# A change to a kernel

A Trainium2 kernel in Tile for eight cores. Each change is traced through the code before it is run; then its result is given, and at the end why.

## The inputs

From the reference program:

~~~python
kernel_name = 'mk_audio_tower_d1_tok_audfeat768_r4_790319'
~~~

The reference program's inputs, by name, type and shape, before any split over the cores:

~~~text
x: bfloat16 [64, 125, 192]
L0_tok_W_w: bfloat16 [192, 192]
L0_tok_W_b: bfloat16 [192]
L0_tok_b: bfloat16 [192]
L0_tok_V_w: bfloat16 [1, 192]
L0_tok_V_b: bfloat16 [1]
L0_tok_P_w: bfloat16 [192, 192]
L0_tok_P_b: bfloat16 [192]
L0_attn_w_q: bfloat16 [8, 192, 96]
L0_attn_w_k: bfloat16 [8, 192, 96]
L0_attn_w_v: bfloat16 [8, 192, 96]
L0_attn_w_o: bfloat16 [8, 96, 192]
L0_attn_rel_emb: bfloat16 [8, 199, 96, 1]
L0_ffn_gate_weight: bfloat16 [8, 192]
L0_ffn_gate_bias: bfloat16 [8]
L0_ffn_w1: bfloat16 [8, 128, 192]
L0_ffn_w2: bfloat16 [8, 192, 128]
L0_ffn_w3: bfloat16 [8, 128, 192]
L0_ffn_sw1: bfloat16 [128, 192]
L0_ffn_sw2: bfloat16 [192, 128]
L0_ffn_sw3: bfloat16 [128, 192]
~~~

## The kernel

This version passes the check below.

~~~python
import concourse.bass as bass
from concourse import mybir
from contextlib import ExitStack
BF = mybir.dt.bfloat16
F32 = mybir.dt.float32
HF = mybir.dt.float16
A = mybir.ActivationFunctionType
OP = mybir.AluOpType
X = mybir.AxisListType.X
NB = 8
S = 125
D = 192
H = 8
DH = 96
NP = 61
E = 8
T = NB * NP
HT = T // 2
SCALE = DH ** -0.5
AXES = ("core_a", "core_b", "hbm")
def input_shard_spec():
    spec = {"x": (AXES, None, None)}
    for n in ("L0_attn_w_q", "L0_attn_w_k", "L0_attn_w_v", "L0_attn_w_o", "L0_ffn_w1", "L0_ffn_w2", "L0_ffn_w3"):
        spec[n] = (AXES, None, None)
    return spec
def kernel(tc, ins, outs):
    nc = tc.nc
    V, S_, G, PE = nc.vector, nc.scalar, nc.gpsimd, nc.tensor
    group = [list(range(8))]
    ET = mybir.EngineType
    with ExitStack() as ctx:
        cst = ctx.enter_context(tc.tile_pool(name="cst", bufs=1))
        wrk = ctx.enter_context(tc.tile_pool(name="wrk", bufs=2))
        psp = ctx.enter_context(tc.tile_pool(name="psp", bufs=7, space=bass.MemoryType.PSUM))
        psa = ctx.enter_context(tc.tile_pool(name="psa", bufs=1, space=bass.MemoryType.PSUM))
        drm = ctx.enter_context(tc.tile_pool(name="drm", bufs=1, space=bass.MemoryType.DRAM))
        ctx.enter_context(tc.manual_schedule(engines={ET.PE, ET.Activation, ET.DVE, ET.Pool}))
        def mm():
            return psp.tile([128, 512], F32, name="mm")
        def tp(dt=BF):
            return psp.tile([128, 1024], dt, name="tp", tag="mm")
        def sb(shape, dt, name):
            return cst.tile(shape, dt, name=name)
        xr = sb([125, 2, 4, D], BF, "xr")
        xs = ins["x"].rearrange("b s d -> (b s) d").rearrange("(hf r j) d -> hf r j d", hf=2, j=4)
        wW = sb([96, 2, D], BF, "wW")
        rows = sb([16, D], BF, "rows")
        w3_ = sb([96, 3, 2, DH], BF, "w3_")
        wo = sb([96, D], BF, "wo")
        wP = sb([96, 2, D], BF, "wP")
        w13 = sb([128, 2, 2, D], BF, "w13")
        w2 = sb([96, 2, 2, 128], BF, "w2")
        rel = sb([128, H, DH], BF, "rel")
        gb = sb([128, E], BF, "gb")
        nc.sync.dma_start(out=xr[0:112, 0], in_=xs[0, 0:112])
        nc.scalar.dma_start(out=xr[112:125, 0], in_=xs[0, 112:125])
        nc.sync.dma_start(out=xr[0:112, 1], in_=xs[1, 0:112])
        nc.sync.dma_start(out=rows[8:9, :], in_=ins["L0_tok_W_b"][None, :])
        nc.sync.dma_start(out=rows[9:10, :], in_=ins["L0_tok_b"][None, :])
        nc.sync.dma_start(out=rows[10:11, :], in_=ins["L0_tok_V_w"][:, :])
        nc.sync.dma_start(out=rows[0:8, :], in_=ins["L0_ffn_gate_weight"][:, :])
        nc.sync.dma_start(out=wP[:], in_=ins["L0_tok_P_w"].rearrange("(c p) t -> p c t", c=2))
        nc.scalar.dma_start(out=wW[:], in_=ins["L0_tok_W_w"].rearrange("(c p) t -> p c t", c=2))
        nc.scalar.dma_start(out=xr[112:125, 1], in_=xs[1, 112:125])
        for i, n in enumerate(("L0_attn_w_q", "L0_attn_w_k", "L0_attn_w_v")):
            nc.scalar.dma_start(out=w3_[:, i], in_=ins[n][0].rearrange("(c p) d -> p c d", c=2))
        nc.scalar.dma_start(out=wo[:], in_=ins["L0_attn_w_o"][0])
        nc.sync.dma_start(out=rel[:], in_=ins["L0_attn_rel_emb"][:, 36:164, :, :].rearrange("h r d o -> r h (d o)"))
        for k, (a, b, c) in enumerate((
            (ins["L0_ffn_w1"][0], ins["L0_ffn_w3"][0], ins["L0_ffn_w2"][0]),
            (ins["L0_ffn_sw1"][:, :], ins["L0_ffn_sw3"][:, :], ins["L0_ffn_sw2"][:, :]),
        )):
            nc.sync.dma_start(out=w13[:, k, 0], in_=a)
            nc.sync.dma_start(out=w13[:, k, 1], in_=b)
            nc.sync.dma_start(out=w2[:, k], in_=c.rearrange("(c p) i -> p c i", c=2))
        ident = sb([128, 128], BF, "ident")
        idh = sb([128, 128], HF, "idh")
        maskT = sb([128, S], BF, "maskT")
        mhalf = sb([128, 4], F32, "mhalf")
        xTB = sb([128, 1000], BF, "xTB")
        PTB = sb([128, D], BF, "PTB")
        WTB = sb([128, D], BF, "WTB")
        xP = sb([S, NB, 194], HF, "xP")
        xPl = sb([S, NB, D], HF, "xPl")
        V.memset(ident[:], 0.0)
        wz = sb([128, 512], BF, "wz")
        V.memset(wz[:], 0.0)
        V.memset(WTB[64:128, :], 0.0)
        V.memset(PTB[64:128, :], 0.0)
        V.memset(maskT[:], 0.0)
        V.memset(xTB[64:128, :], 0.0)
        V.memset(xTB[64:65, :], 1.0)
        V.memset(mhalf[:], -0.5)
        V.memset(xP[:, :, 192:194], 1.0)
        G.affine_select(out=ident[:], in_=ident[:], compare_op=OP.not_equal, fill=1.0, base=0,
                        pattern=[[-1, 128]], channel_multiplier=1)
        for q in (0, 64):
            m = maskT[q:q + 64, :]
            G.affine_select(out=m, in_=m, compare_op=OP.is_ge, fill=-1e30, base=0, pattern=[[1, S]], channel_multiplier=-2)
            G.affine_select(out=m, in_=m, compare_op=OP.is_ge, fill=-1e30, base=3, pattern=[[-1, S]], channel_multiplier=2)
        G.dma_start(out=PTB[64:65, :], in_=ins["L0_tok_P_b"][None, :])
        G.dma_start(out=gb[:], in_=ins["L0_ffn_gate_bias"][None, :].to_broadcast([128, E]))
        tA = sb([128, T], HF, "tA")
        tE = sb([128, T], HF, "tE")
        tO = sb([128, T], HF, "tO")
        t2A = sb([128, T], HF, "t2A")
        t2E = sb([128, T], HF, "t2E")
        t2O = sb([128, T], HF, "t2O")
        brev = sb([128, H, NP], HF, "brev")
        sel = sb([128, 128], BF, "sel")
        perm = sb([128, 2, 2, 122], HF, "perm")
        tri = sb([128, E, E], F32, "tri")
        gb2 = sb([128, E], F32, "gb2")
        Pm = [sb([128, H, 64], HF, f"Pm{i}") for i in range(4)]
        def pool_consts_a():
            G.memset(tE[64:128, :], 0.0)
            G.memset(tO[0:64, :], 0.0)
            G.memset(brev[:], 0.0)
            G.memset(sel[:], 0.0)
            for o in (0, 64):
                G.affine_select(out=sel[:, o:o + 61], in_=sel[:, o:o + 61], compare_op=OP.not_equal, fill=1.0,
                                base=-60, pattern=[[1, 61]], channel_multiplier=1)
            for q in Pm:
                G.memset(q[:, :, 61:64], 0.0)
        def pool_consts_b():
            G.memset(t2E[64:128, :], 0.0)
            G.memset(t2O[0:64, :], 0.0)
            G.memset(perm[:], 0.0)
            for i in range(2):
                v = perm[i * 64:i * 64 + 61]
                G.affine_select(out=v, in_=v, compare_op=OP.not_equal, fill=1.0, base=i * 61,
                                pattern=[[122, 2], [-1, 2], [-2, 122]], channel_multiplier=1)
            G.tensor_tensor(gb2[:], gb[:], gb[:], OP.add)
            G.memset(tri[:], 1.0)
            G.affine_select(out=tri[:], in_=tri[:], compare_op=OP.is_gt, fill=0.0, base=0,
                            pattern=[[1, E], [-1, E]], channel_multiplier=0)
        pool_consts_a()
        def fill(n):
            w = psa.tile([128, 512], F32, name="warm", tag="acc")
            for i in range(n):
                PE.matmul(w[:], wz[:, 0:128], wz[:], start=True, stop=True)
        fill(9)
        smT = sb([128, 2, 16], BF, "smT")
        WTA = sb([128, D], BF, "WTA")
        PTA = sb([128, D], BF, "PTA")
        xTA = sb([128, 1000], BF, "xTA")
        def wtrans(src, tA_, tB_):
            t = tp()
            for c in range(2):
                PE.transpose(t[:, c * 96:c * 96 + 96], src[:, c, 0:128], ident[0:96, 0:96])
            for c in range(2):
                PE.transpose(t[0:64, 192 + c * 96:288 + c * 96], src[:, c, 128:192], ident[0:96, 0:96])
            V.tensor_copy(tA_[:], t[:, 0:192])
            V.tensor_copy(tB_[0:64, :], t[0:64, 192:384])
        for hf in range(2):
            ta = tp()
            tb = tp()
            cs_ = slice(hf * 500, hf * 500 + 500)
            for j in range(4):
                PE.transpose(ta[:, j * 126:j * 126 + S], xr[:, hf, j, 0:128], ident[0:S, 0:S])
            for j in range(4):
                PE.transpose(tb[0:64, j * 126:j * 126 + S], xr[:, hf, j, 128:192], ident[0:S, 0:S])
            V.tensor_copy(xTA[:, cs_].rearrange("p (r j) -> p j r", j=4),
                          ta[:, 0:504].rearrange("p (j r) -> p j r", j=4)[:, :, 0:S])
            S_.copy(xTB[0:64, cs_].rearrange("p (r j) -> p j r", j=4),
                    tb[0:64, 0:504].rearrange("p (j r) -> p j r", j=4)[:, :, 0:S])
            if hf == 0:
                wtrans(wW, WTA, WTB)
        t = tp()
        PE.transpose(t[:, 0:11], rows[0:11, 0:128], ident[0:11, 0:11])
        PE.transpose(t[0:64, 16:27], rows[0:11, 128:192], ident[0:11, 0:11])
        PE.transpose(t[64:128, 16:27], rows[0:11, 128:192], ident[0:11, 0:11])
        V.tensor_copy(smT[:, :, 0:11], t[:, 0:32].rearrange("p (a b) -> p a b", a=2)[:, :, 0:11])
        bias = sb([128, 2], F32, "bias")
        V.tensor_tensor(bias[:], smT[:, :, 8], smT[:, :, 9], OP.add)
        ATA = sb([128, 1000], HF, "ATA")
        ATB = sb([128, 500], HF, "ATB")
        for hf in range(2):
            cs_ = slice(hf * 500, hf * 500 + 500)
            p = mm()
            PE.matmul(p[:, 0:500], WTA[:, 0:128], xTA[:, cs_], start=True, stop=False)
            PE.matmul(p[:, 0:500], WTB[:, 0:128], xTB[:, cs_], start=False, stop=True)
            S_.activation(ATA[:, cs_], p[:, 0:500], A.Tanh, bias=bias[:, 0:1])
        pB = mm()
        for w, xx, st in ((WTA, xTA, True), (WTB, xTB, False)):
            for hf in range(2):
                PE.matmul(pB[hf * 64:hf * 64 + 64, 0:500], w[:, 128:192], xx[:, hf * 500:hf * 500 + 500], start=st, stop=not st)
        S_.activation(ATB[:], pB[:, 0:500], A.Tanh, bias=bias[:, 1:2])
        vrep = sb([128, 2, 64], BF, "vrep")
        V.tensor_copy(vrep[:], smT[:, :, 10:11].to_broadcast([128, 2, 64]))
        mineA = sb([128, 576], HF, "mineA")
        mineE = sb([128, 576], BF, "mineE")
        shW = sb([128, 576], BF, "shW")
        qkv = sb([96, 3, D], BF, "qkv")
        attnW = sb([128, H, 576], HF, "attnW")
        moeW = sb([128, E, 576], BF, "moeW")
        cc1 = tc.collective(replica_groups=group, shared_outs=[attnW[:], moeW[:]], sems=2)
        cc = cc1.__enter__()
        t = tp()
        for i in range(3):
            for c in range(2):
                PE.transpose(t[0:96, i * D + c * 96:i * D + c * 96 + 96], w3_[:, i, c, :], ident[0:96, 0:96])
        V.tensor_copy(qkv[:].rearrange("p a b -> p (a b)"), t[0:96, 0:576])
        def headw():
            p = mm()
            PE.matmul(p[:, 0:192], qkv[:, 1, 0:128], qkv[:, 0, :], start=True, stop=True)
            PE.matmul(p[:, 192:384], qkv[:, 2, 0:128], wo[:], start=True, stop=True)
            p2 = mm()
            PE.matmul(p2[0:64, 0:192], qkv[:, 1, 128:192], qkv[:, 0, :], start=True, stop=True)
            PE.matmul(p2[64:128, 0:192], qkv[:, 2, 128:192], wo[:], start=True, stop=True)
            V.tensor_copy(mineA[:, 0:384], p[:, 0:384])
            V.tensor_copy(mineA[:, 384:576], p2[:, 0:192])
            i1 = cc.remote_dma_broadcast_einops(attnW[:], mineA[:], remote_sem=cc.sems[0], repeat="R p f -> S p R f")
            return i1
        def expw(k, dst, eng):
            t = tp()
            for i in range(2):
                PE.transpose(t[:, i * 128:i * 128 + 128], w13[:, k, i, 0:128], ident[:])
                PE.transpose(t[:, 384 + i * 96:480 + i * 96], w2[:, k, i, :], ident[0:96, 0:96])
            for i in range(2):
                PE.transpose(t[i * 64:i * 64 + 64, 256:384], w13[:, k, i, 128:192], ident[:])
            if eng is V:
                V.tensor_copy(dst[:], t[:, 0:576])
            else:
                S_.copy(dst[:], t[:, 0:576])
        eb = sb([S, 4, 128], HF, "eb")
        ebT = sb([128, 4, S], HF, "ebT")
        def band():
            pl = mm()
            PE.matmul(pl[:, 0:500], ident[:], maskT[:, None, :].to_broadcast([128, 4, S]), start=True, stop=False)
            for hf in range(2):
                PE.matmul(pl[hf * 64:hf * 64 + 64, 0:500], vrep[:, 0, :], ATA[:, hf * 500:hf * 500 + 500], start=False, stop=False)
            for hf in range(2):
                r = slice(hf * 64, hf * 64 + 64)
                PE.matmul(pl[r, 0:500], vrep[r, 1, :], ATB[r, :], start=False, stop=True)
            nm = wrk.tile([128, 4], F32, name="nm")
            V.tensor_reduce(nm[:], pl[:, 0:500].rearrange("p (b t) -> p b t", b=4), X, OP.max, negate=True)
            for j in range(4):
                S_.activation(ebT[:, j, :], pl[:, j * S:j * S + S], A.Exp, bias=nm[:, j:j + 1])
        def band2():
            t = tp(HF)
            for j in range(4):
                PE.transpose(t[0:S, j * 128:j * 128 + 128], ebT[:, j, :], idh[:])
            V.tensor_copy(eb[:, :, 0:64], t[0:S, 0:512].rearrange("p (j q) -> p j q", j=4)[:, :, 0:64])
            V.tensor_copy(eb[:, :, 64:128], t[0:S, 0:512].rearrange("p (j q) -> p j q", j=4)[:, :, 64:128])
        def xproj(b2):
            p = mm()
            for i in range(2):
                c = slice((b2 * 2 + i) * S, (b2 * 2 + i) * S + S)
                PE.matmul(p[0:S, i * D:(i + 1) * D], xTA[:, c], PTA[:], start=True, stop=False)
                PE.matmul(p[0:S, i * D:(i + 1) * D], xTB[:, c], PTB[:], start=False, stop=True)
            bs, pv = slice(b2 * 2, b2 * 2 + 2), p[0:S, 0:2 * D].rearrange("p (a d) -> p a d", a=2)
            S_.copy(xP[:, bs, 0:192], pv)
            los[b2] = pv
        los = {}
        def xproj_lo(b2):
            bs = slice(b2 * 2, b2 * 2 + 2)
            V.tensor_tensor(xPl[:, bs, :], los[b2], xP[:, bs, 0:192], OP.subtract)
        def stats(src, n):
            st = wrk.tile([128, 6], F32, name="st", bufs=4)
            V.bn_stats(st[0:n], src)
            return st
        def layernorm(srcs, dsts, n, sts=None):
            mv = wrk.tile([128, 2, 2], F32, name="mv")
            sts = sts or [stats(srcs[g], n) for g in range(2)]
            for g in range(2):
                V.bn_aggr(mv[0:n, g, :], sts[g][0:n])
            ve = wrk.tile([128, 2], F32, name="ve")
            V.tensor_scalar(ve[0:n], mv[0:n, :, 1], 1e-5, None, OP.add)
            rs = wrk.tile([128, 2], F32, name="rs")
            G.tensor_tensor(rs[0:n], ve[0:n], mhalf[0:n, 0:2], OP.pow)
            yield
            for g in range(2):
                V.tensor_scalar(dsts[g], srcs[g], mv[0:n, g, 0:1], rs[0:n, g:g + 1], OP.subtract, OP.mult)
        h = sb([128, 4, D], F32, "h")
        hh = sb([128, 4, D], HF, "hh")
        hl = sb([128, 4, D], HF, "hl")
        xn = sb([128, 4, D], HF, "xn")
        u = sb([128, 12, T], HF, "u")
        Y = sb([128, 12, T], HF, "Y")
        h2 = sb([122, 4, D], F32, "h2")
        x2 = sb([122, 4, D], HF, "x2")
        def run(gen):
            for _ in gen:
                pass
        def tokens(f):
            gs_ = (2 * f, 2 * f + 1)
            ps, sts = [], []
            de = wrk.tile([128, 2], F32, name="de")
            rd = wrk.tile([128, 2], F32, name="rd")
            mv = wrk.tile([128, 2, 2], F32, name="mv1")
            for g in gs_:
                p = mm()
                for i in range(2):
                    b = g * 2 + i
                    w = eb[:, b % 4, (b // 4) * 64:(b // 4) * 64 + 64]
                    PE.matmul(p[i * 64:i * 64 + 64, 0:193], w, xP[:, b, 0:193], start=True, stop=False)
                    PE.matmul(p[i * 64:i * 64 + 64, 0:192], w, xPl[:, b, :], start=False, stop=True)
                ps.append(p)
            yield
            for k in range(2):
                sts.append(stats(ps[k][:, 0:192], 128))
                V.tensor_copy(de[:, k:k + 1], ps[k][:, 192:193])
            for k in range(2):
                V.bn_aggr(mv[:, k, :], sts[k][:])
            ve = wrk.tile([128, 2], F32, name="ve1")
            V.scalar_tensor_tensor(ve[:], de[:], 1e-5, de[:], OP.mult, OP.mult)
            V.tensor_tensor(ve[:], ve[:], mv[:, :, 1], OP.add)
            rs = wrk.tile([128, 2], F32, name="rs1")
            G.tensor_tensor(rs[:], ve[:], mhalf[:, 0:2], OP.pow)
            V.reciprocal(rd[:], de[:])
            yield
            for k, g in enumerate(gs_):
                V.tensor_scalar(xn[:, g, :], ps[k][:, 0:192], mv[:, k, 0:1], rs[:, k:k + 1], OP.subtract, OP.mult)
            for k, g in enumerate(gs_):
                S_.activation(h[:, g, :], ps[k][:, 0:192], A.Identity, scale=rd[:, k:k + 1])
            ff = slice(2 * f, 2 * f + 2)
            G.tensor_copy(hh[:, ff, :], h[:, ff, :])
            G.tensor_tensor(hl[:, ff, :], h[:, ff, :], hh[:, ff, :], OP.subtract)
            yield
            t = tp(HF)
            for k in range(2):
                g = 2 * f + k
                PE.transpose(t[:, k * 128:k * 128 + 128], xn[:, g, 0:128], idh[:])
            for k in range(2):
                g = 2 * f + k
                PE.transpose(t[0:64, 256 + k * 128:384 + k * 128], xn[:, g, 128:192], idh[:])
                PE.transpose(t[64:128, 256 + k * 128:384 + k * 128], xn[:, g, 128:192], idh[:])
            fs = slice(f * HT, f * HT + HT)
            tv = t[:, 0:512].rearrange("p (c b q) -> p c b q", c=2, b=4)
            V.tensor_copy(tA[:, fs].rearrange("p (b q) -> p b q", b=4), tv[:, 0, :, 0:61])
            V.tensor_copy(tE[0:64, fs].rearrange("p (b q) -> p b q", b=4), tv[0:64, 1, :, 0:61])
            V.tensor_copy(tO[64:128, fs].rearrange("p (b q) -> p b q", b=4), tv[64:128, 1, :, 0:61])
        es = sb([128, H], F32, "es")
        esb = sb([128, H], HF, "esb")
        def posbias0(a, b):
            V.tensor_reduce(es[:, a:b], rel[:, a:b, :], X, OP.add)
            if b == H:
                V.tensor_scalar(esb[:], es[:], 1.0 / SCALE, None, OP.mult)
        def posbias1():
            t = tp(HF)
            PE.transpose(t[0:8, 0:128], esb[:], idh[:])
            est = sb([8, 128], HF, "est")
            S_.copy(est[:], t[0:8, 0:128])
            esd = drm.tile([8, 128], HF, name="esd")
            nc.sync.dma_start(out=esd[:], in_=est[:])
            base = esd[:, :]
            for i0, n in ((0, 48), (48, 13)):
                src = bass.AP(tensor=base.tensor, offset=base.offset + i0 + 3, ap=[[1, n], [128, H], [1, NP]])
                nc.sync.dma_start(out=brev[i0:i0 + n], in_=src)
        V.tensor_copy(idh[:], ident[:])
        wtrans(wP, PTA, PTB)
        posbias0(0, 4)
        band()
        inc1 = headw()
        xproj(0)
        xproj(1)
        band2()
        xproj_lo(0)
        xproj_lo(1)
        xproj(2)
        xproj(3)
        t0, t1 = tokens(0), tokens(1)
        next(t0)
        posbias0(4, 8)
        next(t0)
        fill(3)
        posbias1()
        expw(0, mineE, S_)
        expw(1, shW, S_)
        xproj_lo(2)
        next(t0)
        xproj_lo(3)
        fill(1)
        run(t0)
        next(t1)
        next(t1)
        inc2 = cc.remote_dma_broadcast_einops(moeW[:], mineE[:], remote_sem=cc.sems[1], repeat="R p f -> S p R f")
        cc.wait_inc(cc.sems[0], inc1, acquire=[attnW[:]])
        cc.wait_inc(cc.sems[1], inc2, acquire=[moeW[:]])
        cc1.__exit__(None, None, None)
        VB = sb([128, 4, D], HF, "VB")
        aw = attnW[:].rearrange("p (a two) f -> p two a f", two=2)
        nc.sync.dma_start(out=VB[0:64], in_=aw[64:128, 0, :, 384:576])
        nc.sync.dma_start(out=VB[64:128], in_=aw[64:128, 1, :, 384:576])
        def uproj(f, jj, eng):
            fs = slice(f * HT, f * HT + HT)
            p = mm()
            for k in range(2):
                j = jj * 2 + k
                o = p[:, k * HT:k * HT + HT]
                if j < 8:
                    PE.matmul(o, attnW[:, j, 0:128], tA[:, fs], start=True, stop=False)
                    PE.matmul(o, attnW[:, j, 384:512], tE[:, fs], start=False, stop=True)
                else:
                    for c, (ws, tt) in enumerate((((128, 192), tA), ((512, 576), tE))):
                        for i in range(2):
                            hd = (j - 8) * 2 + i
                            PE.matmul(p[i * 64:i * 64 + 64, k * HT:k * HT + HT], attnW[:, hd, ws[0]:ws[1]], tt[:, fs],
                                      start=(c == 0), stop=(c == 1))
            ov, iv = u[:, jj * 2:jj * 2 + 2, fs], p[:, 0:T].rearrange("p (a t) -> p a t", a=2)
            if eng is V:
                V.tensor_copy(ov, iv)
            else:
                S_.copy(ov, iv)
        def sprod(g):
            p = mm()
            pv = p[:, 0:488]
            PE.matmul(pv, sel[:], brev[:].rearrange("p h k -> p (h k)"), start=True, stop=False)
            cbs = [slice((g * 2 + i) * 61, (g * 2 + i) * 61 + 61) for i in range(2)]
            for i in range(2):
                PE.matmul(p[i * 64:i * 64 + 61, 0:488], tA[:, cbs[i]], u[:, 0:8, cbs[i]], start=False, stop=False)
            for par, tt in ((0, tE), (1, tO)):
                for i in range(2):
                    ph = p[i * 64:i * 64 + 61, 0:488].rearrange("p (a two k) -> p two a k", two=2, k=61)
                    PE.matmul(ph[:, par], tt[:, cbs[i]], u[:, 8:12, cbs[i]], start=False, stop=(par == 1))
            return p
        def softmax(g, p):
            p3 = p[:, 0:488].rearrange("p (h k) -> p h k", h=H)
            mx = wrk.tile([128, H], BF, name="mx")
            V.tensor_reduce(mx[:], p3, X, OP.max, negate=True)
            return mx
        def expo(p, mx):
            PE.matmul(p[:, 0:488], ident[:], mx[:, :, None].to_broadcast([128, H, NP]), start=False, stop=True, skip_group_check=True)
            ex = wrk.tile([128, H, NP], HF, name="ex")
            S_.activation(ex[:], p[:, 0:488].rearrange("p (h k) -> p h k", h=H), A.Exp, scale=SCALE)
            return ex
        def softmax2(g, ex):
            den = wrk.tile([128, H], F32, name="den")
            V.tensor_reduce(den[:], ex[:], X, OP.add)
            V.reciprocal(den[:], den[:])
            G.tensor_tensor(Pm[g][:, :, 0:61], ex[:], den[:, :, None].to_broadcast([128, H, NP]), OP.mult)
        PTs = {}
        def ptrans(g):
            Pg = Pm[g]
            t = tp(HF)
            for hd in range(H):
                for i in range(2):
                    r = slice(i * 64, i * 64 + 64)
                    PE.transpose(t[r, hd * 64:hd * 64 + 64], Pg[r, hd, :], idh[r, r])
            PT = wrk.tile([128, H, 64], HF, name="PT")
            V.tensor_copy(PT[:].rearrange("p h q -> p (h q)"), t[:, 0:512])
            PTs[g] = PT
        def ypart(g):
            PT = PTs[g]
            pAs, pBs = [mm() for _ in range(2)], [mm() for _ in range(2)]
            rs = [slice(i * 64, i * 64 + 64) for i in range(2)]
            cbs = [slice((g * 2 + i) * 61, (g * 2 + i) * 61 + 61) for i in range(2)]
            for i in range(2):
                PE.matmul(pAs[i][:, 0:488], xn[rs[i], g, 0:128], PT[rs[i], :, 0:61], start=True, stop=True)
            for i in range(2):
                PTv = PT[rs[i]].rearrange("p (a two) q -> p two a q", two=2)
                for par in range(2):
                    PE.matmul(pBs[i][par * 64:par * 64 + 64, 0:HT], xn[rs[i], g, 128:192], PTv[:, par, :, 0:61],
                              start=True, stop=True)
            return pAs, pBs, cbs
        def yevA(y, sides=(0, 1)):
            for i in sides:
                S_.copy(Y[:, 0:8, y[2][i]], y[0][i][:, 0:488].rearrange("p (h q) -> p h q", h=8))
        def yevB(y, sides=(0, 1)):
            for i in sides:
                V.tensor_copy(Y[:, 8:12, y[2][i]], y[1][i][:, 0:HT].rearrange("p (h q) -> p h q", h=4))
        cwbs, cwhs, h2st = {}, {}, {}
        def oproj(f):
            for tau in range(2):
                k = 2 * f + tau
                p = mm()
                o = p[0:122, 0:192]
                for gl in range(2):
                    for i, part in enumerate((hh, hl)):
                        PE.matmul(o, perm[:, gl, tau, :], part[:, 2 * f + gl, :], start=(gl + i == 0), stop=False)
                tok = slice(f * HT + tau, f * HT + HT, 2)
                for j in range(12):
                    rhs = attnW[:, j, 192:384] if j < 8 else VB[:, j - 8, :]
                    PE.matmul(o, Y[:, j, tok], rhs, start=False, stop=(j == 11))
                yield
                h2st[k] = stats(o, 122)
                S_.copy(h2[:, k, :], o)
                yield
        def norm2(f):
            yield from layernorm([h2[:, 2 * f + k, :] for k in range(2)], [x2[:, 2 * f + k, :] for k in range(2)], 122,
                                 [h2st[2 * f + k] for k in range(2)])
            yield
            fs = slice(f * HT, f * HT + HT)
            t = tp(HF)
            for k in range(2):
                g = 2 * f + k
                PE.transpose(t[:, k * 122:k * 122 + 122], x2[:, g, 0:128], idh[0:122, 0:122])
            for k in range(2):
                g = 2 * f + k
                PE.transpose(t[0:64, 256 + k * 122:378 + k * 122], x2[:, g, 128:192], idh[0:122, 0:122])
                PE.transpose(t[64:128, 256 + k * 122:378 + k * 122], x2[:, g, 128:192], idh[0:122, 0:122])
            V.tensor_copy(t2A[:, fs], t[:, 0:HT])
            V.tensor_copy(t2E[0:64, fs], t[0:64, 256:256 + HT])
            V.tensor_copy(t2O[64:128, fs], t[64:128, 256:256 + HT])
            yield
        def route(f, eng):
            pg = mm()
            for k in range(2):
                c = slice(f * HT + k * 122, f * HT + k * 122 + 122)
                PE.matmul(pg[0:122, k * 8:k * 8 + 8], t2A[:, c], smT[:, 0, 0:8], start=True, stop=False)
                PE.matmul(pg[0:122, k * 8:k * 8 + 8], t2E[:, c], smT[:, 1, 0:8], start=False, stop=True)
            cw = wrk.tile([122, 2, E + 1], F32, name="cw")
            G.memset(cw[:, :, E:E + 1], 1e-6)
            th = wrk.tile([122, 2, E], F32, name="th")
            S_.activation(th[:].rearrange("p g e -> p (g e)"), pg[0:122, 0:16], A.Tanh, scale=0.5)
            yield
            sv = wrk.tile([122, 2, E], F32, name="sv")
            V.tensor_tensor(sv[:], th[:], gb2[0:122, None, :].to_broadcast([122, 2, E]), OP.add)
            yield
            gs = wrk.tile([122, 2, 4], F32, name="gs")
            s2_ = sv[:].rearrange("p g (a two) -> p g a two", two=2)
            V.tensor_tensor(gs[:], s2_[:, :, :, 0], s2_[:, :, :, 1], OP.add)
            def pair(v, n):
                return v[:, :, None, :].to_broadcast([122, 2, n, n]), v[:, :, :, None].to_broadcast([122, 2, n, n])
            eq8 = wrk.tile([122, 2, E, E], F32, name="eq8")
            gt8 = wrk.tile([122, 2, E, E], F32, name="gt8")
            bt4 = wrk.tile([122, 2, 4, 8], F32, name="bt4")
            V.tensor_tensor(eq8[:], *pair(sv, E), OP.is_equal)
            yield
            V.tensor_tensor(bt4[:, :, :, 4:8], *pair(gs, 4), OP.is_equal)
            V.tensor_tensor(bt4[:, :, :, 0:4], *pair(gs, 4), OP.is_gt)
            yield
            V.tensor_tensor(bt4[:, :, :, 4:8], bt4[:, :, :, 4:8], tri[0:122, None, 0:4, 0:4].to_broadcast([122, 2, 4, 4]), OP.mult)
            V.tensor_tensor(gt8[:], *pair(sv, E), OP.is_gt)
            yield
            rk4 = wrk.tile([122, 2, 4], F32, name="rk4")
            V.tensor_reduce(rk4[:], bt4[:], X, OP.add)
            V.tensor_tensor(eq8[:], eq8[:], tri[0:122, None, :, :].to_broadcast([122, 2, E, E]), OP.mult)
            yield
            gon = wrk.tile([122, 2, E], F32, name="gon")
            V.tensor_scalar(gon[:].rearrange("p g (a two) -> p g a two", two=2), rk4[:, :, :, None].to_broadcast([122, 2, 4, 2]),
                            1.5, None, OP.is_lt)
            V.tensor_tensor(gt8[:], gt8[:], eq8[:], OP.add)
            yield
            sc = wrk.tile([122, 2, E], F32, name="sc")
            V.tensor_scalar(sc[:], th[:], 0.5, 0.5, OP.mult, OP.add)
            V.tensor_tensor(gt8[:], gt8[:], gon[:, :, None, :].to_broadcast([122, 2, E, E]), OP.mult)
            yield
            V.tensor_tensor(sc[:], sc[:], gon[:], OP.mult)
            rk8 = wrk.tile([122, 2, E], F32, name="rk8")
            V.tensor_reduce(rk8[:], gt8[:], X, OP.add)
            yield
            V.scalar_tensor_tensor(cw[:, :, 0:E], rk8[:], 1.5, sc[:], OP.is_lt, OP.mult)
            yield
            cs = wrk.tile([122, 2], F32, name="cs")
            V.tensor_reduce(cs[:], cw[:], X, OP.add)
            yield
            V.reciprocal(cs[:], cs[:])
            yield
            cwh = wrk.tile([122, 2, E], HF, name="cwh")
            V.tensor_tensor(cwh[:], cw[:, :, 0:E], cs[:, :, None].to_broadcast([122, 2, E]), OP.mult)
            cwhs[f] = cwh
        def spread(f, e0):
            if f not in cwbs:
                cwbs[f] = wrk.tile([128, E, HT], HF, name="cwb")
            p = mm()
            for k in range(2):
                for tau in range(2):
                    c0 = k * HT + tau * 122
                    PE.matmul(p[:, c0:c0 + 122], cwhs[f][:, tau, e0 + k:e0 + k + 1].to_broadcast([122, 128]),
                              idh[0:122, 0:122], start=True, stop=True)
            S_.copy(cwbs[f][:, e0:e0 + 2, :], p[:, 0:T].rearrange("p (a t) -> p a t", a=2))
        outv = outs[0].rearrange("b p d -> (b p) d").rearrange("(r f s t) d -> f s r (t d)", r=8, f=2, t=2)
        every = [sb([122, 8, 2 * D], BF, f"every{f}") for f in range(2)]
        def moe(f, grp):
            fs = slice(f * HT, f * HT + HT)
            accf = psa.tile([128, 512], F32, name="accf", tag="acc")
            acc = accf[0:122, 0:384].rearrange("p (a d) -> p a d", a=2)
            def first(es_):
                p1, p3 = mm(), mm()
                for k, e in enumerate(es_):
                    w = shW if e < 0 else moeW[:, e]
                    o1 = p1[:, k * HT:k * HT + HT]
                    o3 = p3[:, k * HT:k * HT + HT]
                    PE.matmul(o1, w[:, 0:128], t2A[:, fs], start=True, stop=False)
                    PE.matmul(o1, w[:, 256:384], t2E[:, fs], start=False, stop=True)
                    PE.matmul(o3, w[:, 128:256], t2A[:, fs], start=True, stop=False)
                    PE.matmul(o3, w[:, 256:384], t2O[:, fs], start=False, stop=True)
                n = len(es_)
                sl = wrk.tile([128, 2, HT], HF, name="sl", bufs=3)
                S_.activation(sl[:, 0:n], p1[:, 0:n * HT].rearrange("p (a t) -> p a t", a=n), A.Silu)
                return sl, p3
            def mid(es_, sl, p3, eng):
                n = len(es_)
                if es_[0] >= 0:
                    sl2 = wrk.tile([128, 2, HT], HF, name="sl2", bufs=3)
                    eng.tensor_tensor(sl2[:, 0:n], sl[:, 0:n], cwbs[f][:, es_[0]:es_[0] + n, :], OP.mult)
                    sl = sl2
                ue = wrk.tile([128, 2, HT], HF, name="ue", bufs=3)
                V.tensor_tensor(ue[:, 0:n], sl[:, 0:n], p3[:, 0:n * HT].rearrange("p (a t) -> p a t", a=n), OP.mult)
                return ue
            def last(es_, ue):
                for k, e in enumerate(es_):
                    w = shW if e < 0 else moeW[:, e]
                    for tau in range(2):
                        PE.matmul(acc[:, tau, :], ue[:, k, tau * 122:tau * 122 + 122], w[:, 384:576],
                                  start=(e == grp[0][0] and tau == 0), stop=(e == grp[-1][-1]), skip_group_check=True)
            st = {}
            def fin():
                o = sb([122, 2, D], BF, f"o{f}")
                V.tensor_tensor(o[:], acc[:], h2[:, 2 * f:2 * f + 2, :], OP.add)
                return o
            def do(what, i, eng=V):
                if what == "first":
                    st[i] = first(grp[i])
                elif what == "mid":
                    st[i] = mid(grp[i], *st[i], eng)
                else:
                    last(grp[i], st[i])
            return do, fin
        def step(gen):
            try:
                next(gen)
                return None
            except StopIteration as s:
                return (s.value,)
        def steps(gen, n):
            for _ in range(n):
                if step(gen) is not None:
                    break
        uproj(0, 0, V)
        uproj(0, 1, S_)
        next(t1)
        uproj(0, 4, S_)
        uproj(0, 5, V)
        run(t1)
        uproj(0, 2, V)
        uproj(0, 3, S_)
        pool_consts_b()
        s0 = sprod(0)
        s1 = sprod(1)
        sm0 = softmax(0, s0)
        ex0 = expo(s0, sm0)
        uproj(1, 0, S_)
        sm1 = softmax(1, s1)
        ex1 = expo(s1, sm1)
        uproj(1, 4, S_)
        softmax2(0, ex0)
        uproj(1, 1, V)
        softmax2(1, ex1)
        uproj(1, 5, S_)
        uproj(1, 2, S_)
        uproj(1, 3, V)
        ptrans(0)
        s2 = sprod(2)
        y0 = ypart(0)
        sm2 = softmax(2, s2)
        yevA(y0)
        ptrans(1)
        ex2 = expo(s2, sm2)
        s3 = sprod(3)
        yevB(y0)
        y1 = ypart(1)
        sm3 = softmax(3, s3)
        yevA(y1)
        ex3 = expo(s3, sm3)
        yevB(y1)
        fill(1)
        softmax2(2, ex2)
        softmax2(3, ex3)
        run(oproj(0))
        n0 = norm2(0)
        next(n0)
        ptrans(2)
        fill(3)
        y2 = ypart(2)
        yevA(y2)
        next(n0)
        ptrans(3)
        run(n0)
        y3 = ypart(3)
        yevA(y3, (0,))
        yevB(y2)
        r0 = route(0, V)
        next(r0)
        yevA(y3, (1,))
        next(r0)
        yevB(y3, (0,))
        next(r0)
        yevB(y3, (1,))
        op1 = oproj(1)
        pairs = [[0, 1], [2, 3], [4, 5], [6, 7]]
        m0, fin0 = moe(0, [[-1]] + pairs)
        m0("first", 0)
        next(op1)
        steps(r0, 20)
        m0("mid", 0)
        next(op1)
        next(op1)
        run(op1)
        n1 = norm2(1)
        next(n1)
        spread(0, 0)
        spread(0, 2)
        m0("first", 1)
        m0("last", 0)
        next(n1)
        m0("first", 2)
        m0("mid", 1)
        spread(0, 4)
        run(n1)
        m0("first", 3)
        m0("mid", 2, G)
        r1 = route(1, V)
        next(r1)
        m0("last", 1)
        steps(r1, 4)
        spread(0, 6)
        m0("first", 4)
        m0("last", 2)
        m0("mid", 3, G)
        steps(r1, 5)
        m1, fin1 = moe(1, pairs + [[-1]])
        m1("first", 0)
        m0("last", 3)
        steps(r1, 20)
        m0("mid", 4, G)
        m1("first", 1)
        spread(1, 0)
        spread(1, 2)
        m0("last", 4)
        o0 = fin0()
        m1("mid", 0)
        m1("first", 2)
        spread(1, 4)
        spread(1, 6)
        m1("mid", 1, G)
        m1("last", 0)
        m1("first", 3)
        m1("last", 1)
        m1("mid", 2)
        m1("first", 4)
        m1("last", 2)
        m1("mid", 3)
        m1("mid", 4)
        m1("last", 3)
        m1("last", 4)
        o1 = fin1()
        cc2 = tc.collective(replica_groups=group, shared_outs=[every[0][:], every[1][:]], sems=4)
        cc = cc2.__enter__()
        def gather(f, o, parts, slots):
            incs = []
            for (a, b), s in zip(parts, slots):
                incs.append(cc.remote_dma_broadcast_einops(every[f][a:b], o[a:b].rearrange("p t d -> p (t d)"),
                                                           remote_sem=cc.sems[s], repeat="R p f -> S p R f"))
            for (a, b), s, inc in zip(parts, slots, incs):
                cc.wait_inc(cc.sems[s], inc, acquire=[every[f][a:b]])
                while a < b:
                    n = (b - a) // 16 * 16 or b - a
                    nc.sync.dma_start(out=outv[f, a:a + n], in_=every[f][a:a + n])
                    a += n
        gather(0, o0, ((0, 122),), (0,))
        gather(1, o1, ((0, 48), (48, 96), (96, 122)), (1, 2, 3))
        cc2.__exit__(None, None, None)
~~~

## The check

Each version is built for the chip and then run in the instruction-level simulator with its race detector on. The run must end, and the outputs must be finite and agree with the reference within bounds. A version can fail by a data race, a semaphore race, a deadlock, NaN or inf, wrong values, a read of memory that it has not written, or a refusal by the build. The simulator fills memory that was never written with NaN and refuses most reads of bytes that still belong to an earlier tile. Tile gives a tile its slot at its first write; tiles of one tag take their slots in the order in which the code first writes them, while other ready work may be reordered; a deadlock over slots is found when the kernel is built.

## Change 1, to the kernel above

~~~diff
--- before.py
+++ after.py
@@ -44,7 +44,8 @@
         xr = sb([125, 2, 4, D], BF, "xr")
         xs = ins["x"].rearrange("b s d -> (b s) d").rearrange("(hf r j) d -> hf r j d", hf=2, j=4)
         wW = sb([96, 2, D], BF, "wW")
-        rows = sb([16, D], BF, "rows")
+        rows = sb([9, D], BF, "rows")
+        brow = sb([2, D], BF, "brow")
         w3_ = sb([96, 3, 2, DH], BF, "w3_")
         wo = sb([96, D], BF, "wo")
         wP = sb([96, 2, D], BF, "wP")
@@ -55,9 +56,9 @@
         nc.sync.dma_start(out=xr[0:112, 0], in_=xs[0, 0:112])
         nc.scalar.dma_start(out=xr[112:125, 0], in_=xs[0, 112:125])
         nc.sync.dma_start(out=xr[0:112, 1], in_=xs[1, 0:112])
-        nc.sync.dma_start(out=rows[8:9, :], in_=ins["L0_tok_W_b"][None, :])
-        nc.sync.dma_start(out=rows[9:10, :], in_=ins["L0_tok_b"][None, :])
-        nc.sync.dma_start(out=rows[10:11, :], in_=ins["L0_tok_V_w"][:, :])
+        nc.sync.dma_start(out=brow[0:1, :], in_=ins["L0_tok_W_b"][None, :])
+        nc.sync.dma_start(out=brow[1:2, :], in_=ins["L0_tok_b"][None, :])
+        nc.sync.dma_start(out=rows[8:9, :], in_=ins["L0_tok_V_w"][:, :])
         nc.sync.dma_start(out=rows[0:8, :], in_=ins["L0_ffn_gate_weight"][:, :])
         nc.sync.dma_start(out=wP[:], in_=ins["L0_tok_P_w"].rearrange("(c p) t -> p c t", c=2))
         nc.scalar.dma_start(out=wW[:], in_=ins["L0_tok_W_w"].rearrange("(c p) t -> p c t", c=2))
@@ -65,6 +66,9 @@
         for i, n in enumerate(("L0_attn_w_q", "L0_attn_w_k", "L0_attn_w_v")):
             nc.scalar.dma_start(out=w3_[:, i], in_=ins[n][0].rearrange("(c p) d -> p c d", c=2))
         nc.scalar.dma_start(out=wo[:], in_=ins["L0_attn_w_o"][0])
+        tiny = sb([1, 2], F32, "tiny")
+        V.memset(tiny[:], 0.0)
+        S_.activation(tiny[:], tiny[:], A.Tanh)
         nc.sync.dma_start(out=rel[:], in_=ins["L0_attn_rel_emb"][:, 36:164, :, :].rearrange("h r d o -> r h (d o)"))
         for k, (a, b, c) in enumerate((
             (ins["L0_ffn_w1"][0], ins["L0_ffn_w3"][0], ins["L0_ffn_w2"][0]),
@@ -101,11 +105,8 @@
         G.dma_start(out=PTB[64:65, :], in_=ins["L0_tok_P_b"][None, :])
         G.dma_start(out=gb[:], in_=ins["L0_ffn_gate_bias"][None, :].to_broadcast([128, E]))
         tA = sb([128, T], HF, "tA")
-        tE = sb([128, T], HF, "tE")
-        tO = sb([128, T], HF, "tO")
-        t2A = sb([128, T], HF, "t2A")
-        t2E = sb([128, T], HF, "t2E")
-        t2O = sb([128, T], HF, "t2O")
+        tB = sb([128, T], HF, "tB")
+        t2 = sb([128, 2, T], HF, "t2")
         brev = sb([128, H, NP], HF, "brev")
         sel = sb([128, 128], BF, "sel")
         perm = sb([128, 2, 2, 122], HF, "perm")
@@ -113,8 +114,6 @@
         gb2 = sb([128, E], F32, "gb2")
         Pm = [sb([128, H, 64], HF, f"Pm{i}") for i in range(4)]
         def pool_consts_a():
-            G.memset(tE[64:128, :], 0.0)
-            G.memset(tO[0:64, :], 0.0)
             G.memset(brev[:], 0.0)
             G.memset(sel[:], 0.0)
             for o in (0, 64):
@@ -123,8 +122,6 @@
             for q in Pm:
                 G.memset(q[:, :, 61:64], 0.0)
         def pool_consts_b():
-            G.memset(t2E[64:128, :], 0.0)
-            G.memset(t2O[0:64, :], 0.0)
             G.memset(perm[:], 0.0)
             for i in range(2):
                 v = perm[i * 64:i * 64 + 61]
@@ -139,8 +136,9 @@
             w = psa.tile([128, 512], F32, name="warm", tag="acc")
             for i in range(n):
                 PE.matmul(w[:], wz[:, 0:128], wz[:], start=True, stop=True)
-        fill(9)
-        smT = sb([128, 2, 16], BF, "smT")
+        fill(7)
+        smT = sb([128, 2, 10], BF, "smT")
+        bias = sb([128, 2], F32, "bias")
         WTA = sb([128, D], BF, "WTA")
         PTA = sb([128, D], BF, "PTA")
         xTA = sb([128, 1000], BF, "xTA")
@@ -152,6 +150,12 @@
                 PE.transpose(t[0:64, 192 + c * 96:288 + c * 96], src[:, c, 128:192], ident[0:96, 0:96])
             V.tensor_copy(tA_[:], t[:, 0:192])
             V.tensor_copy(tB_[0:64, :], t[0:64, 192:384])
+        def rtrans(src, n):
+            t = tp()
+            PE.transpose(t[:, 0:n], src[0:n, 0:128], ident[0:n, 0:n])
+            PE.transpose(t[0:64, 16:16 + n], src[0:n, 128:192], ident[0:n, 0:n])
+            PE.transpose(t[64:128, 16:16 + n], src[0:n, 128:192], ident[0:n, 0:n])
+            return t
         for hf in range(2):
             ta = tp()
             tb = tp()
@@ -166,13 +170,10 @@
                     tb[0:64, 0:504].rearrange("p (j r) -> p j r", j=4)[:, :, 0:S])
             if hf == 0:
                 wtrans(wW, WTA, WTB)
-        t = tp()
-        PE.transpose(t[:, 0:11], rows[0:11, 0:128], ident[0:11, 0:11])
-        PE.transpose(t[0:64, 16:27], rows[0:11, 128:192], ident[0:11, 0:11])
-        PE.transpose(t[64:128, 16:27], rows[0:11, 128:192], ident[0:11, 0:11])
-        V.tensor_copy(smT[:, :, 0:11], t[:, 0:32].rearrange("p (a b) -> p a b", a=2)[:, :, 0:11])
-        bias = sb([128, 2], F32, "bias")
-        V.tensor_tensor(bias[:], smT[:, :, 8], smT[:, :, 9], OP.add)
+                t = rtrans(brow, 2)
+                V.tensor_reduce(bias[:], t[:, 0:32].rearrange("p (a b) -> p a b", a=2)[:, :, 0:2], X, OP.add)
+        t = rtrans(rows, 9)
+        V.tensor_copy(smT[:, :, 0:9], t[:, 0:32].rearrange("p (a b) -> p a b", a=2)[:, :, 0:9])
         ATA = sb([128, 1000], HF, "ATA")
         ATB = sb([128, 500], HF, "ATB")
         for hf in range(2):
@@ -187,12 +188,12 @@
                 PE.matmul(pB[hf * 64:hf * 64 + 64, 0:500], w[:, 128:192], xx[:, hf * 500:hf * 500 + 500], start=st, stop=not st)
         S_.activation(ATB[:], pB[:, 0:500], A.Tanh, bias=bias[:, 1:2])
         vrep = sb([128, 2, 64], BF, "vrep")
-        V.tensor_copy(vrep[:], smT[:, :, 10:11].to_broadcast([128, 2, 64]))
-        mineA = sb([128, 576], HF, "mineA")
+        V.tensor_copy(vrep[:], smT[:, :, 8:9].to_broadcast([128, 2, 64]))
+        mineA = sb([128, 672], HF, "mineA")
         mineE = sb([128, 576], BF, "mineE")
         shW = sb([128, 576], BF, "shW")
         qkv = sb([96, 3, D], BF, "qkv")
-        attnW = sb([128, H, 576], HF, "attnW")
+        attnW = sb([128, H, 672], HF, "attnW")
         moeW = sb([128, E, 576], BF, "moeW")
         cc1 = tc.collective(replica_groups=group, shared_outs=[attnW[:], moeW[:]], sems=2)
         cc = cc1.__enter__()
@@ -207,9 +208,11 @@
             PE.matmul(p[:, 192:384], qkv[:, 2, 0:128], wo[:], start=True, stop=True)
             p2 = mm()
             PE.matmul(p2[0:64, 0:192], qkv[:, 1, 128:192], qkv[:, 0, :], start=True, stop=True)
-            PE.matmul(p2[64:128, 0:192], qkv[:, 2, 128:192], wo[:], start=True, stop=True)
+            PE.matmul(p2[64:128, 0:192], qkv[:, 1, 128:192], qkv[:, 0, :], start=True, stop=True)
+            for i in range(2):
+                PE.matmul(p2[i * 64:i * 64 + 64, 192:288], qkv[:, 2, 128:192], wo[:, i * 96:i * 96 + 96], start=True, stop=True)
             V.tensor_copy(mineA[:, 0:384], p[:, 0:384])
-            V.tensor_copy(mineA[:, 384:576], p2[:, 0:192])
+            V.tensor_copy(mineA[:, 384:672], p2[:, 0:288])
             i1 = cc.remote_dma_broadcast_einops(attnW[:], mineA[:], remote_sem=cc.sems[0], repeat="R p f -> S p R f")
             return i1
         def expw(k, dst, eng):
@@ -329,8 +332,7 @@
             fs = slice(f * HT, f * HT + HT)
             tv = t[:, 0:512].rearrange("p (c b q) -> p c b q", c=2, b=4)
             V.tensor_copy(tA[:, fs].rearrange("p (b q) -> p b q", b=4), tv[:, 0, :, 0:61])
-            V.tensor_copy(tE[0:64, fs].rearrange("p (b q) -> p b q", b=4), tv[0:64, 1, :, 0:61])
-            V.tensor_copy(tO[64:128, fs].rearrange("p (b q) -> p b q", b=4), tv[64:128, 1, :, 0:61])
+            V.tensor_copy(tB[:, fs].rearrange("p (b q) -> p b q", b=4), tv[:, 1, :, 0:61])
         es = sb([128, H], F32, "es")
         esb = sb([128, H], HF, "esb")
         def posbias0(a, b):
@@ -362,8 +364,8 @@
         xproj(3)
         t0, t1 = tokens(0), tokens(1)
         next(t0)
+        next(t0)
         posbias0(4, 8)
-        next(t0)
         fill(3)
         posbias1()
         expw(0, mineE, S_)
@@ -381,23 +383,29 @@
         cc1.__exit__(None, None, None)
         VB = sb([128, 4, D], HF, "VB")
         aw = attnW[:].rearrange("p (a two) f -> p two a f", two=2)
-        nc.sync.dma_start(out=VB[0:64], in_=aw[64:128, 0, :, 384:576])
-        nc.sync.dma_start(out=VB[64:128], in_=aw[64:128, 1, :, 384:576])
+        for i in range(2):
+            for c in range(2):
+                nc.sync.dma_start(out=VB[i * 64:i * 64 + 64, :, c * 96:c * 96 + 96], in_=aw[c * 64:c * 64 + 64, i, :, 576:672])
         def uproj(f, jj, eng):
             fs = slice(f * HT, f * HT + HT)
             p = mm()
-            for k in range(2):
-                j = jj * 2 + k
-                o = p[:, k * HT:k * HT + HT]
-                if j < 8:
-                    PE.matmul(o, attnW[:, j, 0:128], tA[:, fs], start=True, stop=False)
-                    PE.matmul(o, attnW[:, j, 384:512], tE[:, fs], start=False, stop=True)
-                else:
-                    for c, (ws, tt) in enumerate((((128, 192), tA), ((512, 576), tE))):
-                        for i in range(2):
-                            hd = (j - 8) * 2 + i
-                            PE.matmul(p[i * 64:i * 64 + 64, k * HT:k * HT + HT], attnW[:, hd, ws[0]:ws[1]], tt[:, fs],
-                                      start=(c == 0), stop=(c == 1))
+            os_ = [p[:, k * HT:k * HT + HT] for k in range(2)]
+            if jj < 4:
+                for k in range(2):
+                    PE.matmul(os_[k], attnW[:, jj * 2 + k, 0:128], tA[:, fs], start=(k == 0), stop=False, skip_group_check=True)
+                for k in range(2):
+                    r = slice(k * 64, k * 64 + 64)
+                    PE.matmul(os_[k], attnW[r, jj * 2 + k, 384:512], tB[r, fs], start=False, stop=True, skip_group_check=True)
+            else:
+                for k in range(2):
+                    for i in range(2):
+                        PE.matmul(os_[k][i * 64:i * 64 + 64], attnW[:, (jj - 4) * 4 + k * 2 + i, 128:192], tA[:, fs],
+                                  start=(k == 0), stop=False, skip_group_check=True)
+                for k in range(2):
+                    r = slice(k * 64, k * 64 + 64)
+                    for i in range(2):
+                        PE.matmul(os_[k][i * 64:i * 64 + 64], attnW[r, (jj - 4) * 4 + k * 2 + i, 512:576], tB[r, fs],
+                                  start=False, stop=True, skip_group_check=True)
             ov, iv = u[:, jj * 2:jj * 2 + 2, fs], p[:, 0:T].rearrange("p (a t) -> p a t", a=2)
             if eng is V:
                 V.tensor_copy(ov, iv)
@@ -410,10 +418,11 @@
             cbs = [slice((g * 2 + i) * 61, (g * 2 + i) * 61 + 61) for i in range(2)]
             for i in range(2):
                 PE.matmul(p[i * 64:i * 64 + 61, 0:488], tA[:, cbs[i]], u[:, 0:8, cbs[i]], start=False, stop=False)
-            for par, tt in ((0, tE), (1, tO)):
+            for par in range(2):
+                r = slice(par * 64, par * 64 + 64)
                 for i in range(2):
                     ph = p[i * 64:i * 64 + 61, 0:488].rearrange("p (a two k) -> p two a k", two=2, k=61)
-                    PE.matmul(ph[:, par], tt[:, cbs[i]], u[:, 8:12, cbs[i]], start=False, stop=(par == 1))
+                    PE.matmul(ph[:, par], tB[r, cbs[i]], u[r, 8:12, cbs[i]], start=False, stop=(par == 1))
             return p
         def softmax(g, p):
             p3 = p[:, 0:488].rearrange("p (h k) -> p h k", h=H)
@@ -490,16 +499,14 @@
                 g = 2 * f + k
                 PE.transpose(t[0:64, 256 + k * 122:378 + k * 122], x2[:, g, 128:192], idh[0:122, 0:122])
                 PE.transpose(t[64:128, 256 + k * 122:378 + k * 122], x2[:, g, 128:192], idh[0:122, 0:122])
-            V.tensor_copy(t2A[:, fs], t[:, 0:HT])
-            V.tensor_copy(t2E[0:64, fs], t[0:64, 256:256 + HT])
-            V.tensor_copy(t2O[64:128, fs], t[64:128, 256:256 + HT])
+            V.tensor_copy(t2[:, :, fs], t[:, 0:512].rearrange("p (c q) -> p c q", c=2)[:, :, 0:HT])
             yield
         def route(f, eng):
             pg = mm()
             for k in range(2):
                 c = slice(f * HT + k * 122, f * HT + k * 122 + 122)
-                PE.matmul(pg[0:122, k * 8:k * 8 + 8], t2A[:, c], smT[:, 0, 0:8], start=True, stop=False)
-                PE.matmul(pg[0:122, k * 8:k * 8 + 8], t2E[:, c], smT[:, 1, 0:8], start=False, stop=True)
+                PE.matmul(pg[0:122, k * 8:k * 8 + 8], t2[:, 0, c], smT[:, 0, 0:8], start=True, stop=False)
+                PE.matmul(pg[0:122, k * 8:k * 8 + 8], t2[0:64, 1, c], smT[0:64, 1, 0:8], start=False, stop=True)
             cw = wrk.tile([122, 2, E + 1], F32, name="cw")
             G.memset(cw[:, :, E:E + 1], 1e-6)
             th = wrk.tile([122, 2, E], F32, name="th")
@@ -573,10 +580,10 @@
                     w = shW if e < 0 else moeW[:, e]
                     o1 = p1[:, k * HT:k * HT + HT]
                     o3 = p3[:, k * HT:k * HT + HT]
-                    PE.matmul(o1, w[:, 0:128], t2A[:, fs], start=True, stop=False)
-                    PE.matmul(o1, w[:, 256:384], t2E[:, fs], start=False, stop=True)
-                    PE.matmul(o3, w[:, 128:256], t2A[:, fs], start=True, stop=False)
-                    PE.matmul(o3, w[:, 256:384], t2O[:, fs], start=False, stop=True)
+                    PE.matmul(o1, w[:, 0:128], t2[:, 0, fs], start=True, stop=False)
+                    PE.matmul(o3, w[:, 128:256], t2[:, 0, fs], start=True, stop=False)
+                    PE.matmul(o1, w[0:64, 256:384], t2[0:64, 1, fs], start=False, stop=True)
+                    PE.matmul(o3, w[64:128, 256:384], t2[64:128, 1, fs], start=False, stop=True)
                 n = len(es_)
                 sl = wrk.tile([128, 2, HT], HF, name="sl", bufs=3)
                 S_.activation(sl[:, 0:n], p1[:, 0:n * HT].rearrange("p (a t) -> p a t", a=n), A.Silu)
@@ -684,11 +691,12 @@
         m0, fin0 = moe(0, [[-1]] + pairs)
         m0("first", 0)
         next(op1)
-        steps(r0, 20)
-        m0("mid", 0)
+        steps(r0, 7)
         next(op1)
         next(op1)
+        steps(r0, 20)
         run(op1)
+        m0("mid", 0)
         n1 = norm2(1)
         next(n1)
         spread(0, 0)
~~~

### Trace

1. Diff, in order.
 - `rows` shrinks to 9 rows and new `brow` [2,192] takes the two biases. `tok_V_w` moves to `rows[8:9]`.
 - `tiny` gets a memset and a Tanh.
 - `tE`/`tO` become one `tB`. `t2A/t2E/t2O` become `t2` [128,2,488]. Four Pool memsets go.
 - `fill(9)` becomes `fill(7)`. `smT` gets 10 columns and `bias` is declared earlier.
 - `rtrans` is added. `bias` comes from a reduce out of PSUM. `vrep` reads column 8.
 - `mineA`/`attnW` widen to 672. `headw` writes p2 columns 0:288.
 - `tokens` writes `tB` in one copy. One `next(t0)` moves ahead of `posbias0(4, 8)`.
 - `VB` is loaded by four DMAs.
 - `uproj`, `sprod`, `route` and `moe.first` use half-height (64-row) operands.
 - `steps(r0, …)` and `m0("mid", 0)` move.

2. Are all bytes of `brow`, `bias` and `smT` written first? `rtrans(brow, 2)` writes columns 0:2 on 128 partitions, and 16:18 on 0:64 and 64:128. The reduce view `[:, :, 0:2]` reads columns 0, 1, 16, 17, all written. `bias` is F32, so the add is not into a narrow type. `rtrans(rows, 9)` writes 0:9 and 16:25, and the copy takes exactly those. The odd count zeroes half-words 9 and 25, which nobody reads. `vrep` reads column 8, which is now V_w. The sum is the old `smT[:, :, 8] + smT[:, :, 9]`.

3. `tiny`: the memset of [1,2] comes before the in-place Tanh on the same tile, so Tile makes the semaphore. Closed.

4. Do the removed memsets leave unwritten reads? `tB[:, fs]` is written from `tv[:, 1, :, 0:61]` on 128 partitions. Its source holds the same transpose in rows 0:64 and 64:128, so no zero half is needed if every reader takes one half. The readers are `tB[r, …]` in `uproj` and `sprod`, each with 64 rows. `t2` copies columns 0:244 and 256:500 of t. The transposes write 0:244 and 256:500 on both halves. The readers use `t2[0:64, 1]`, `t2[64:128, 1]` or all of `t2[:, 0]`. No stale bytes.

5. Layout of `attnW`: 384:576 holds k[128:192] by q, now in both partition halves. 576:672 holds v by wo, with column half c in partitions c*64. The VB DMA for (i, c) copies `aw[c*64.., i, :, 576:672]`, shape [64,4,96], to `VB[i*64.., :, c*96..]`. Head a*2+i, all 192 columns: four DMAs fill 2x2 blocks, the whole tile. It matches `Y[:, 8:12]`, where par*64 holds the heads of that parity. The p2 matmuls at columns 192:288 use `start=True` after the 0:192 groups have ended, so clearing bits loses nothing. All of `mineA` is written.

6. `uproj` values and bits, jj=0. `os_[0]` is columns 0:244 and `os_[1]` 244:488 of one bank. With k=0, `start=True` clears the bank's bits and overwrites 0:244. With k=1, start=False, the bits of 244:488 are clear, so it overwrites. Then k=0 adds with rows 0:64 and k=1 adds with rows 64:128; both halves hold the same weights. For jj=4 and 5, heads are `(jj-4)*4 + k*2 + i`: 0..3 and 4..7, as before. k=0 starts each 64-partition half separately, clearing only its own quadrants. The arithmetic is right.

7. Where do those two adds run in the array? `attnW[0:64, 0, 384:512]` with `tB[0:64, fs]` sits at row tile 0. `attnW[64:128, 1, 384:512]` with `tB[64:128, fs]` sits at row tile 64. Both are 64 rows by 128 columns, 244 moving columns, issued one after the other, and both write partitions 0:128 of the same bank p. The Trainium skill's TensorE page says matmuls in distinct row groups run concurrently (start about 4 ns apart). Its PSUM page says different row tiles may not access the same bank at the same time and that software must order them, with PSUM_COLLISION measured at 4 or more fp32 columns on one bank × quadrant.

8. Does anything order them? Both are on PE and write disjoint columns, and nothing waits between them. Two TensorE instructions get queue order only from Tile, which does not suffice across row tiles. Starting in program order and ending in program order does not keep their writes apart in time. So the hazard stands in every `uproj(f, 0..3)`. For jj>=4 the order is (row 0, col 0), (row 0, col 64), (row 64, col 0), (row 64, col 64) into one bank: again the same quadrants from two row tiles, unordered.

9. `sprod`: par=0 uses `tB[0:64]` and par=1 uses `tB[64:128]`, and for the same i both write `p[i*64:i*64+61]` of one bank. Their columns interleave by head, so the bank × quadrant is shared too. The old code used K=128 with zeroed halves, hence one row tile.

10. Do earlier passages already do this? `ypart` puts row halves into separate `pAs[i]`/`pBs[i]` banks. `ptrans` and `band` pair row half r with output half r, so the quadrants differ. None shares a quadrant across row tiles.

11. `moe.first`: rows 0:64 go to p1 and rows 64:128 to p3, different banks; the next trip's K=128 matmul overlaps both row halves. `route`: a K=128 matmul then rows 0:64, overlapping rows, then K=128. Neither has two disjoint row tiles in one bank.

12. Reordered `r0`: three yields done, 7 more reach the tenth (`cw`), and `steps(r0, 20)` finishes `cwhs[0]` before `spread(0, 0)`. p3 of first(0) is held over the two `oproj(1)` tiles: at most four live tags of seven, and `mid` precedes `n1`. The extra `rtrans` tile is read by DVE, which waits only on earlier PE work. Moving `next(t0)` ahead moves no PE work. No cycle over slots.

13. Weighing: data flow, layouts, written bits and slots all hold. The one fault is the pair of row tiles writing one bank × quadrant, first in `uproj(0, 0, V)`. Forecast: a PSUM bank conflict between unordered TensorE writes. The doubt is whether the detector models concurrency inside one PE queue; if not, the values are right and the version would pass.

Verdict before the run: it fails with a data race (chance of passing: 38 in 100).

### Result

The version failed with a data race.

~~~text
concourse.bass_interp.WorkerRaceCondition: Worker process crashed during simulation: 1 (exit code 1), 2 (exit code 1), 3 (exit code 1), 4 (exit code 1), 5 (exit code 1), 6 (exit code 1), 7 (exit code 1), 8 (exit code 1)
Worker 1 raised bass_rust.PsumBankConflict: PSUM bank conflict (core 0): PE WRITE(mm_484) and the earlier PE WRITE(mm_484) both use PSUM bank 4, partitions 0-31, and nothing orders them: the earlier instruction is PE instruction #248 and engine PE is only synchronized with PE instructions through #226. PSUM collision: two Tensor Engine matmuls from different row tiles (stationary operands at SBUF partitions 0 and 64, tiling mode 64x128) write the same PSUM bank quadrant (partitions 0-127 and 0-127) without ordering. The PE array runs different row tiles of one tiling mode concurrently; on trn2 [cut]
Prior Instruction I-487 :  PE Matmult wait:S[DVE_88]>=46 out=[dt.float32@mm_484_set:[[512, 128], [1, 244]]] in=[dt.float16@tB_182_set:[[488, 64], [1, 244]], dt.float16@attnW_281_set+384:[[5376, 64], [1, 128]]] start_tensor_calc=False stop_tensor_calc=True tile_size=(64, 128) tile_position=(0, 0) ldweights=False  layer=timed_kernel
Current Instruction I-488 :  PE Matmult out=[dt.float32@mm_484_set+244:[[512, 128], [1, 244]]] in=[dt.float16@tB_182_set+31232:[[488, 64], [1, 244]], dt.float16@attnW_281_set+345120:[[5376, 64], [1, 128]]] start_tensor_calc=False stop_tensor_calc=True tile_size=(64, 128) tile_position=(64, 0) ldweights=False  update:S[PE_88]+=4 layer=timed_kernel
Prior Instruction Traceback:
File "kernel.py", line 629, in kernel
uproj(0, 0, V)
File "kernel.py", line 398, in uproj
PE.matmul(os_[k], attnW[r, jj * 2 + k, 384:512], tB[r, fs], start=False, stop=True, skip_group_check=True)
~~~

## Trying a fix

Step 7 found it: I-487 at row tile 0 and I-488 at row tile 64 write `mm_484`, bank 4, unordered, in `uproj(0, 0, V)`. Steps 8 and 9 name the same slip for `jj` 4, 5 and `sprod`; a repair needs one row tile per bank quadrant in all three.

~~~diff
--- before.py
+++ after.py
@@ -280,5 +280,6 @@
         hl = sb([128, 4, D], HF, "hl")
         xn = sb([128, 4, D], HF, "xn")
-        u = sb([128, 12, T], HF, "u")
+        u = sb([128, 8, T], HF, "u")
+        uB = sb([128, H, HT], HF, "uB")
         Y = sb([128, 12, T], HF, "Y")
         h2 = sb([122, 4, D], F32, "h2")
@@ -395,17 +396,20 @@
                     PE.matmul(os_[k], attnW[:, jj * 2 + k, 0:128], tA[:, fs], start=(k == 0), stop=False, skip_group_check=True)
                 for k in range(2):
-                    r = slice(k * 64, k * 64 + 64)
-                    PE.matmul(os_[k], attnW[r, jj * 2 + k, 384:512], tB[r, fs], start=False, stop=True, skip_group_check=True)
+                    PE.matmul(os_[k], attnW[0:64, jj * 2 + k, 384:512], tB[0:64, fs], start=False, stop=True, skip_group_check=True)
+                ov, iv = u[:, jj * 2:jj * 2 + 2, fs], p[:, 0:T].rearrange("p (a t) -> p a t", a=2)
             else:
-                for k in range(2):
+                h0 = (jj - 4) * 4
+                tav = tA[:, fs].rearrange("p (a two q) -> p two a q", two=2, q=61)
+                for m in range(4):
                     for i in range(2):
-                        PE.matmul(os_[k][i * 64:i * 64 + 64], attnW[:, (jj - 4) * 4 + k * 2 + i, 128:192], tA[:, fs],
-                                  start=(k == 0), stop=False, skip_group_check=True)
-                for k in range(2):
-                    r = slice(k * 64, k * 64 + 64)
+                        PE.matmul(p[i * 64:i * 64 + 64, m * 122:m * 122 + 122], attnW[:, h0 + m, 128:192], tav[:, i],
+                                  start=(m == 0), stop=False, skip_group_check=True)
+                for m in range(4):
                     for i in range(2):
-                        PE.matmul(os_[k][i * 64:i * 64 + 64], attnW[r, (jj - 4) * 4 + k * 2 + i, 512:576], tB[r, fs],
+                        r = slice(i * 64, i * 64 + 64)
+                        tbv = tB[r, fs].rearrange("p (a two q) -> p two a q", two=2, q=61)
+                        PE.matmul(p[r, m * 122:m * 122 + 122], attnW[r, h0 + m, 512:576], tbv[:, i],
                                   start=False, stop=True, skip_group_check=True)
-            ov, iv = u[:, jj * 2:jj * 2 + 2, fs], p[:, 0:T].rearrange("p (a t) -> p a t", a=2)
+                ov, iv = uB[:, h0:h0 + 4, f * 122:f * 122 + 122], p[:, 0:T].rearrange("p (a t) -> p a t", a=4)
             if eng is V:
                 V.tensor_copy(ov, iv)
@@ -419,9 +423,7 @@
             for i in range(2):
                 PE.matmul(p[i * 64:i * 64 + 61, 0:488], tA[:, cbs[i]], u[:, 0:8, cbs[i]], start=False, stop=False)
-            for par in range(2):
-                r = slice(par * 64, par * 64 + 64)
-                for i in range(2):
-                    ph = p[i * 64:i * 64 + 61, 0:488].rearrange("p (a two k) -> p two a k", two=2, k=61)
-                    PE.matmul(ph[:, par], tB[r, cbs[i]], u[r, 8:12, cbs[i]], start=False, stop=(par == 1))
+            for i in range(2):
+                r = slice(i * 64, i * 64 + 64)
+                PE.matmul(p[i * 64:i * 64 + 61, 0:488], tB[r, cbs[i]], uB[r, :, g * 61:g * 61 + 61], start=False, stop=True)
             return p
         def softmax(g, p):
~~~

Heads in `u[:, 0:8]` use row tile 0 only. The rest pair row half i with output half i, as `band` does; `uB` holds all eight heads for batches of parity i, so `sprod` needs no crossing. Columns come to 4 × 122 = 488, and `uB` takes exactly the space cut from `u`. The risks are the new token order, the split views as moving operands, and a fault later in the changed code. Chance of passing: 83 in 100.

The patched version passed the check.

The run confirms that the patched version meets the check; it was not run on a chip. The patch cures the fault and adds no wait. One row tile per bank quadrant was not the only possible repair: two row tiles may also write one quadrant where something other than queue order keeps their writes apart. It gives up two row halves side by side for `jj` below 4, so `attnW[64:128, :, 384:512]` is sent but never read. For `jj` 4 and 5 each call issues 16 matmuls instead of 8. The parts for `jj` 4 and 5 and for `sprod` were not tested alone.

## Why change 1 failed

The rule is in the Trainium skill's PSUM page: different row tiles may not write one bank quadrant at the same time, disjoint columns included, and software must order them. Before the change, the 128-row operands with zeroed halves in `tE` and `tO` kept these matmuls on one row tile. The fault is real on a chip: the page reports error 1004, measured at 4 or more fp32 columns per matmul, and each matmul here writes 244.

The trace in hindsight. The forecast before the first run was right. Steps 7 and 8 decided it: two row tiles, one bank, and queue order alone. The result settles step 13's doubt about concurrency inside the PE queue. The further places that steps 8 and 9 named, `jj` of 4 or 5 and `sprod`, were not reported, because the first conflict stopped the simulation. The patched version has the pattern at none of them: there each row half writes only the output half of the same number.

To carry over. When full-height matmuls padded with zeros are cut to their nonzero 64-row halves, list the output bank and quadrants of each row tile: two different row tiles of one tiling mode with nothing ordering them need separate PSUM tiles or separate quadrants, even when their columns are disjoint.
